# A change to a kernel

A Trainium2 kernel in Tile for eight cores. Each change is traced through the code before it is run; then its result is given, and at the end why.

## The inputs

From the reference program:

~~~python
kernel_name = 'mk_adj_resnorm_d1_adj_r2_9131c3'
_drawn_inputs = setup_float32
def setup_float32(seed: int=0):
    np.random.seed(seed)
    _w = jnp.asarray
    def _rec_inputs():
        import jax
        import jax.numpy as jnp
        _gk = jax.random.key(0)
        x = -0.0005963 + 1.001 * jax.random.normal(jax.random.fold_in(_gk, 1), (2048, 256), jnp.float32)
        _a = jax.random.bernoulli(jax.random.fold_in(_gk, 2), 0.00390625, (2048, 2048))
        _af = _a.astype(jnp.float32)
        adj = _af
        return (x, adj)
    x, adj = _rec_inputs()
    def _L0_gnn_setup():
        import jax, jax.numpy as jnp
        import numpy as np
        N = 3072
        D_IN = 256
        D_OUT = 256
        DENSITY = 0.005
        key = jax.random.key(0)
        ks = jax.random.split(key, 12)
        x = jax.random.normal(ks[0], (N, D_IN), dtype=jnp.float32)
        adj_a = (jax.random.uniform(ks[1], (N, N)) < DENSITY).astype(jnp.float32)
        adj_b = (jax.random.uniform(ks[2], (N, N)) < DENSITY).astype(jnp.float32)
        W_sa = jax.random.normal(ks[3], (D_IN, D_OUT), dtype=jnp.float32) * (1.414 / np.sqrt(D_IN + D_OUT))
        a_sa = jax.random.normal(ks[4], (1, 2 * D_OUT), dtype=jnp.float32) * (1.414 / np.sqrt(1 + 2 * D_OUT))
        stdv = 1.0 / np.sqrt(D_OUT)
        W_gcnb = jax.random.uniform(ks[5], (D_IN, D_OUT), minval=-stdv, maxval=stdv, dtype=jnp.float32)
        b_gcnb = jax.random.uniform(ks[6], (D_OUT,), minval=-stdv, maxval=stdv, dtype=jnp.float32)
        s = 1.0 / np.sqrt(2 * D_IN)
        Wa = jax.random.uniform(ks[7], (1, 2 * D_IN), minval=-s, maxval=s, dtype=jnp.float32)
        ba = jax.random.uniform(ks[8], (1,), minval=-s, maxval=s, dtype=jnp.float32)
        Wb = jax.random.uniform(ks[9], (1, 2 * D_IN), minval=-s, maxval=s, dtype=jnp.float32)
        bb = jax.random.uniform(ks[10], (1,), minval=-s, maxval=s, dtype=jnp.float32)
        return {'x': x, 'adj_a': adj_a, 'adj_b': adj_b, 'W_sa': W_sa, 'a_sa': a_sa, 'W_gcnb': W_gcnb, 'b_gcnb': b_gcnb, 'Wa': Wa, 'ba': ba, 'Wb': Wb, 'bb': bb}
    _L0_gnn_all = _L0_gnn_setup()
    _L0_gnn_in = {k: v for k, v in _L0_gnn_all.items() if k in ('W_sa', 'a_sa', 'W_gcnb', 'b_gcnb', 'Wa', 'ba', 'Wb', 'bb')}
    del _L0_gnn_all
    return {'x': x, 'adj': adj, 'L0_gnn_W_sa': _L0_gnn_in['W_sa'], 'L0_gnn_a_sa': _L0_gnn_in['a_sa'], 'L0_gnn_W_gcnb': _L0_gnn_in['W_gcnb'], 'L0_gnn_b_gcnb': _L0_gnn_in['b_gcnb'], 'L0_gnn_Wa': _L0_gnn_in['Wa'], 'L0_gnn_ba': _L0_gnn_in['ba'], 'L0_gnn_Wb': _L0_gnn_in['Wb'], 'L0_gnn_bb': _L0_gnn_in['bb']}
def setup_float32(seed=0):
    import zlib
    import numpy as np
    out = dict(_drawn_inputs(seed))
    spreads = {}
    factors = {'L0_gnn_a_sa': 2.762, 'L0_gnn_b_gcnb': 8.0, 'L0_gnn_Wa': 2.769}
    for name, (base, spread) in spreads.items():
        noise = np.random.default_rng([zlib.crc32(name.encode()), seed]).standard_normal(out[name].shape)
        drawn = base * np.exp(spread * noise) if base else spread * noise
        out[name] = jnp.asarray(drawn.astype(out[name].dtype))
    for name, factor in factors.items():
        out[name] = (out[name] * factor).astype(out[name].dtype)
    return out
def setup_inputs():
    return {k: jnp.asarray(v).astype(jnp.bfloat16) for k, v in setup_float32(0).items()}
~~~

## The kernel

This version passes the check below.

~~~python
import concourse.bass as bass
import concourse.tile as tile
from concourse import mybir
from concourse.libnrt import PhysicalAddress, get_dma_mask_from_physical, logical_to_physical_core_id
from concourse.masks import make_identity
F32 = mybir.dt.float32
BF = mybir.dt.bfloat16
ALU = mybir.AluOpType
ACTF = mybir.ActivationFunctionType
ENG = mybir.EngineType
GROUPS = [list(range(8))]
GS = 258
HS = 258
def input_shard_spec():
    return {
        "adj": (("core_a", "core_b", "hbm"), None),
        "x": (("core_a", "core_b", "hbm"), None),
    }
def kernel(tc, ins, outs):
    nc = tc.nc
    x, adj = ins["x"], ins["adj"]
    W, a = ins["L0_gnn_W_sa"], ins["L0_gnn_a_sa"]
    Wg, bg = ins["L0_gnn_W_gcnb"], ins["L0_gnn_b_gcnb"]
    Wa, ba, Wb, bb = ins["L0_gnn_Wa"], ins["L0_gnn_ba"], ins["L0_gnn_Wb"], ins["L0_gnn_bb"]
    out = outs[0]
    with (
        tc.sbuf_pool(name="const", bufs=1) as cp,
        tc.sbuf_pool(name="work", bufs=2) as wp,
        tc.psum_pool(name="ps_tr", bufs=2) as ptr,
        tc.psum_pool(name="ps_acc", bufs=1) as pacc,
        tc.manual_schedule(engines={ENG.PE, ENG.SP, ENG.Activation, ENG.DVE, ENG.Pool}),
    ):
        xo = cp.tile([128, 2, 256], BF, name="xo")
        W_sb = cp.tile([128, 2, 256], BF, name="W_sb")
        Wg_sb = cp.tile([128, 2, 256], BF, name="Wg_sb")
        adj_sb = [[cp.tile([128, 1024], BF, name=f"adj{t}{g}") for g in range(2)] for t in range(2)]
        a_row = cp.tile([1, 512], BF, name="a_row")
        wrow = cp.tile([8, 128], BF, name="wrow")
        brow = cp.tile([1, 258], BF, name="brow")
        adj_v = adj.rearrange("(p t) (g j) -> t g p j", t=2, g=2)
        nc.gpsimd.dma_start(out=a_row[:], in_=a[:, :])
        nc.gpsimd.dma_start(out=wrow[0:4, :], in_=Wa.rearrange("o (h f) -> (o h) f", h=4))
        nc.sync.dma_start(out=xo[:], in_=x.rearrange("(p t) d -> p t d", t=2))
        nc.sync.dma_start(out=W_sb[:], in_=W.rearrange("(k p) o -> p k o", p=128))
        nc.sync.dma_start(out=Wg_sb[:], in_=Wg.rearrange("(k p) o -> p k o", p=128))
        for t in range(2):
            for g in range(2):
                nc.sync.dma_start(out=adj_sb[t][g][:], in_=adj_v[t, g])
        wu = cp.tile([128, 128], BF, name="wu")
        nc.vector.memset(wu[:], 0.0)
        mhalf = cp.tile([128, 1], F32, name="mhalf")
        nc.vector.memset(mhalf[:], -0.5)
        ones = cp.tile([1, 128], BF, name="ones")
        nc.vector.memset(ones[:], 1.0)
        ident = cp.tile([128, 128], BF, name="ident")
        make_identity(nc, ident[:])
        nc.gpsimd.dma_start(out=wrow[4:8, :], in_=Wb.rearrange("o (h f) -> (o h) f", h=4))
        warm = cp.tile([128, 1], F32, name="warm")
        nc.scalar.activation(out=warm[:], in_=mhalf[:], func=ACTF.Exp)
        my_g = [cp.tile([128, GS], BF, name=f"my_g{t}") for t in range(2)]
        my_h = [cp.tile([128, HS], BF, name=f"my_h{t}") for t in range(2)]
        my_s = cp.tile([128, 2], F32, name="my_s")
        all_s = cp.tile([128, 8, 2], F32, name="all_s")
        all_g = [cp.tile([128, 8, GS], BF, name=f"all_g{t}") for t in range(2)]
        all_h = [cp.tile([128, 8, HS], BF, name=f"all_h{t}") for t in range(2)]
        y_all = [cp.tile([128, 8, 256], BF, name=f"y_all{t}") for t in range(2)]
        for t in range(2):
            nc.vector.memset(my_h[t][:, 256:HS], 0.0)
        wu_ps = pacc.tile([128, 128], F32, name="U0")
        def busy(n):
            for _ in range(n):
                nc.tensor.matmul(wu_ps[:], lhsT=wu[:], rhs=wu[:], start=True, stop=True)
        busy(19)
        with tc.collective(
            replica_groups=GROUPS,
            shared_outs=[t[:] for t in (all_s, *all_g, *all_h, *y_all)],
            sems=8,
        ) as cc:
            def spread(sem, every, mine, pattern="R p d -> S p R d"):
                inc = cc.remote_dma_broadcast_einops(every, mine, remote_sem=cc.sems[sem], repeat=pattern)
                cc.wait_inc(cc.sems[sem], inc, acquire=[every])
            def to_rank0(pieces, before):
                for arm in tc.SwitchCoreId([ENG.Pool, ENG.SP, ENG.DVE]):
                    rank = arm.logical % 8
                    chip = arm.logical - rank
                    def phys(lg):
                        return logical_to_physical_core_id(lg, arm.node_id_4, trn_type="TRN2")
                    root = phys(chip)
                    for (t, ps, sem), ahead in zip(pieces, before):
                        if ahead:
                            ahead()
                        if rank:
                            pa = PhysicalAddress.from_phys(root, node_id=arm.node_id_4)
                            cc.remote_dma(
                                y_all[t][ps, rank, :], y_all[t][ps, 0, :], remote_sem=cc.sems[sem], pid=pa.pnc,
                                routing_id=pa.rid, dma_engine_mask=get_dma_mask_from_physical(arm.pa.phys, root))
                        else:
                            inc = sum(get_dma_mask_from_physical(phys(chip + r), root).bit_count() for r in range(1, 8))
                            cc.wait_inc(cc.sems[sem], inc, acquire=[y_all[t][ps]])
                            nc.sync.dma_start(out=out.rearrange("(r p t) d -> t p r d", r=8, t=2)[t][ps], in_=y_all[t][ps])
            xoT = [cp.tile([128, 2, 128], BF, name=f"xoT{k}") for k in range(2)]
            aB = [pacc.tile([128, 256], F32, name=n) for n in ("U1", "misc")]
            def spread_a(l):
                nc.tensor.matmul(aB[l][:], lhsT=ones[:], rhs=a_row[:, l * 256 : (l + 1) * 256], start=True, stop=True)
            for k in range(2):
                ps = ptr.tile([128, 2, 128], BF, name="aT_ps")
                for t in range(2):
                    nc.tensor.transpose(ps[:, t, :], xo[:, t, k * 128 : (k + 1) * 128], ident[:])
                nc.scalar.copy(out=xoT[k][:], in_=ps[:])
            spread_a(1)
            spread_a(0)
            wT = pacc.tile([128, 2, 2, 2], BF, name="tps")
            nc.tensor.transpose(wT[:].rearrange("p l h k -> p (l h k)"), wrow[:], ident[0:8, 0:8])
            busy(1)
            w32 = cp.tile([128, 2, 2], F32, name="w32")
            junk = [cp.tile([128, 256], F32, name=f"junk{k}") for k in range(2)]
            def fold_a(l, k):
                nc.vector.scalar_tensor_tensor(
                    out=junk[k][:], in0=W_sb[:, k, :], scalar=1.0, in1=aB[l][:],
                    op0=ALU.mult, op1=ALU.mult, accum_out=w32[:, k, l : l + 1],
                )
            for k in range(2):
                fold_a(1, k)
            cols = cp.tile([128, 2, 2, 3], BF, name="cols")
            nc.vector.tensor_copy(out=cols[:, 0, :, 2:3], in_=w32[:, :, 1:2])
            nc.vector.tensor_copy(out=cols[:, :, :, 0:2].rearrange("p h k l -> p l h k"), in_=wT[:])
            fold_a(0, 0)
            G = [pacc.tile([128, 260], F32, name=f"G{t}") for t in range(2)]
            U = [pacc.tile([128, 260], F32, name=f"U{t}") for t in range(2)]
            def own(ps, t, cols, first=True, ks=(0, 1)):
                for k in ks:
                    nc.tensor.matmul(ps, lhsT=xoT[k][:, t, :], rhs=cols[:, k, :],
                                     start=(first and k == 0), stop=(k == 1), skip_group_check=True)
            own(G[0][:, 0:256], 0, Wg_sb)
            nc.scalar.copy(out=my_g[0][:, 0:256], in_=G[0][:, 0:256])
            own(G[1][:, 0:256], 1, Wg_sb, ks=(0,))
            rows = ptr.tile([128, 2, 3], F32, name="aT_ps")
            for t in range(2):
                own(rows[:, t], t, cols[:, 0], first=(t == 0))
            nc.vector.tensor_scalar(out=my_s[:], in0=rows[:, :, 2], scalar1=-0.99, scalar2=None, op0=ALU.mult)
            spread(7, all_s[:], my_s[:])
            for t in range(2):
                nc.vector.tensor_copy(out=my_g[t][:, 256:258], in_=rows[:, t, 0:2])
            spread(0, all_g[0][:], my_g[0][:])
            own(G[1][:, 0:256], 1, Wg_sb, ks=(1,))
            nc.scalar.copy(out=my_g[1][:, 0:256], in_=G[1][:, 0:256])
            spread(1, all_g[1][:], my_g[1][:])
            own(U[0][:, 0:256], 0, W_sb)
            fold_a(0, 1)
            own(U[1][:, 0:256], 1, W_sb)
            q = cp.tile([128, 2, 1], F32, name="q")
            nc.scalar.activation(out=q[:, :, 0], in_=my_s[:], func=ACTF.Exp, scale=0.01 / 0.99)
            wlB = cp.tile([128, 2, 128], BF, name="wlB")
            nc.vector.tensor_copy(out=wlB[:], in_=w32[:, :, 0:1].to_broadcast([128, 2, 128]))
            for t in range(2):
                nc.vector.tensor_copy(out=my_h[t][:, 256:257], in_=q[:, t])
                nc.scalar.activation(out=my_h[t][:, 0:256], in_=U[t][:, 0:256], func=ACTF.Copy, scale=q[:, t])
                spread(2 + t, all_h[t][:], my_h[t][:])
            nc.gpsimd.dma_start(out=brow[:, 0:256], in_=bg.rearrange("(o f) -> o f", o=1))
            nc.gpsimd.dma_start(out=brow[:, 256:257], in_=ba.rearrange("(o f) -> o f", o=1))
            nc.gpsimd.dma_start(out=brow[:, 257:258], in_=bb.rearrange("(o f) -> o f", o=1))
            aT = [[cp.tile([128, 2, 4, 128], BF, name=f"aT{t}{g}") for g in range(2)] for t in range(2)]
            eT = [[cp.tile([128, 2, 4, 128], BF, name=f"eT{t}{g}") for g in range(2)] for t in range(2)]
            E1 = [cp.tile([128, 2, 4, 2, 128], BF, name=f"E{g}") for g in range(2)]
            def transposes(t, g):
                ps = (ptr if t == 0 else pacc).tile([128, 2, 4, 128], BF, name="aT_ps" if t == 0 else f"U{g}")
                for b in range(2):
                    for r in range(4):
                        nc.tensor.transpose(
                            ps[:, b, r, :],
                            adj_sb[t][g][:, r * 256 : (r + 1) * 256].rearrange("p (q b) -> p b q", b=2)[:, b, :],
                            ident[:])
                nc.vector.tensor_copy(out=aT[t][g][:], in_=ps[:])
            transposes(0, 0)
            slB = pacc.tile([128, 260], F32, name="misc")
            for k in range(2):
                nc.tensor.matmul(slB[:, 0:256], lhsT=wlB[:, k], rhs=xoT[k][:].rearrange("p t i -> p (t i)"),
                                 start=(k == 0), stop=(k == 1), skip_group_check=True)
            for t in range(2):
                own(slB[:, 256 + t : 257 + t], t, wlB[:, :, 0:1], False)
            transposes(0, 1)
            Gs = [pacc.tile([128, 260], F32, name=f"G{t}") for t in range(2)]
            transposes(1, 0)
            transposes(1, 1)
            for t in range(2):
                nc.tensor.matmul(Gs[t][:, 0:258], lhsT=ones[:], rhs=brow[:], start=True, stop=False, skip_group_check=True)
            for t in range(2):
                own(Gs[t][:, 256:258], t, cols[:, 1, :, 0:2], False)
            el = cp.tile([128, 2], F32, name="el")
            nc.scalar.activation(out=el[:], in_=slB[:, 256:258], func=ACTF.Exp, scale=0.01)
            eps = cp.tile([128, 2], F32, name="eps")
            nc.vector.tensor_scalar(out=eps[:], in0=el[:], scalar1=1e-5, scalar2=None, op0=ALU.mult)
            def bound(g, b, rs):
                for r4 in rs:
                    nc.scalar.activation(out=E1[g][:, b, r4].rearrange("p t i -> p (t i)"), in_=slB[:, 0:256],
                                         func=ACTF.Exp, scale=-0.99, bias=all_s[:, g * 4 + r4, b : b + 1])
            mk = [[cp.tile([128, 2, 4, 128], BF, name=f"mk{t}{g}") for g in range(2)] for t in range(2)]
            def mask(t, g):
                nc.vector.tensor_scalar(out=mk[t][g][:], in0=aT[t][g][:], scalar1=0.0, scalar2=None, op0=ALU.not_equal)
            def weights(t, g, b=slice(0, 2)):
                nc.vector.tensor_tensor(
                    out=eT[t][g][:, b].rearrange("p b r i -> p (b r) i"), in0=mk[t][g][:, b].rearrange("p b r i -> p (b r) i"),
                    in1=E1[g][:, b, :, t, :].rearrange("p b r i -> p (b r) i"), op=ALU.min)
            Us = [(pacc.tile([128, 129], F32, name=f"U{t}"), ptr.tile([128, 128], F32, name="aT_ps")) for t in range(2)]
            def agg(t, b, g):
                for r4 in range(4):
                    nc.tensor.matmul(Gs[t][:, 0:258], lhsT=aT[t][g][:, b, r4, :], rhs=all_g[b][:, g * 4 + r4, 0:258],
                                     start=False, stop=(b == 1 and g == 1 and r4 == 3), skip_group_check=True)
            def attend(t, g, part):
                ps, sl = Us[t][part], (slice(128, 257), slice(0, 128))[part]
                for b in range(2):
                    for r4 in range(4):
                        nc.tensor.matmul(ps[:], lhsT=eT[t][g][:, b, r4, :], rhs=all_h[b][:, g * 4 + r4, sl],
                                         start=(g == 0 and b == 0 and r4 == 0), stop=(g == 1 and b == 1 and r4 == 3))
            att = cp.tile([128, 2, 2], F32, name="att")
            iatt = cp.tile([128, 2, 2], F32, name="iatt")
            zg = [cp.tile([128, 256], F32, name=f"zg{t}") for t in range(2)]
            def gate():
                for t in range(2):
                    nc.scalar.activation(out=att[:, t], in_=Gs[t][:, 256:258], func=ACTF.Tanh, scale=0.5)
                nc.vector.tensor_scalar(out=att[:], in0=att[:], scalar1=0.5, scalar2=0.5, op0=ALU.mult, op1=ALU.add)
                nc.vector.tensor_scalar(out=iatt[:, 1], in0=att[:, :, 0], scalar1=1e-30, scalar2=None, op0=ALU.max)
                nc.vector.reciprocal(out=iatt[:, 0], in_=iatt[:, 1])
                nc.vector.tensor_tensor(out=iatt[:, 1], in0=iatt[:, 0], in1=eps[:], op=ALU.mult)
                for t in range(2):
                    nc.scalar.activation(out=zg[t][:], in_=Gs[t][:, 0:256], func=ACTF.Copy, scale=att[:, t, 1:2])
            hs = [slice(128, 256), slice(0, 128)]
            z = [cp.tile([128, 256], F32, name=f"z{t}") for t in range(2)]
            th = [cp.tile([128, 256], F32, name=f"th{t}") for t in range(2)]
            y = [cp.tile([128, 256], F32, name=f"y{t}") for t in range(2)]
            den = [cp.tile([128, 2], F32, name=f"den{t}") for t in range(2)]
            st = [cp.tile([128, 2, 6], F32, name=f"st{t}") for t in range(2)]
            mv = [cp.tile([128, 2], F32, name=f"mv{t}") for t in range(2)]
            ve = [cp.tile([128, 1], F32, name=f"ve{t}") for t in range(2)]
            rstd = [cp.tile([128, 1], F32, name=f"rstd{t}") for t in range(2)]
            def steps(t):
                def norm():
                    nc.vector.tensor_scalar(out=den[t][:, 0:1], in0=Us[t][0][:, 128:129], scalar1=iatt[:, 0, t : t + 1],
                                            scalar2=iatt[:, 1, t : t + 1], op0=ALU.mult, op1=ALU.add)
                def inv():
                    nc.vector.reciprocal(out=den[t][:, 1:2], in_=den[t][:, 0:1])
                def comb(h):
                    s = hs[h]
                    nc.vector.scalar_tensor_tensor(out=z[t][:, s], in0=Us[t][h][:, 0:128], scalar=den[t][:, 1:2],
                                                   in1=zg[t][:, s], op0=ALU.mult, op1=ALU.add)
                    nc.scalar.activation(out=th[t][:, s], in_=z[t][:, s], func=ACTF.Tanh, scale=0.5)
                def resid(s):
                    nc.vector.scalar_tensor_tensor(out=y[t][:, s], in0=th[t][:, s], scalar=0.5, in1=xo[:, t, s],
                                                   op0=ALU.mult, op1=ALU.add)
                def stats(h):
                    nc.vector.bn_stats(out=st[t][:, h, :], in_=y[t][:, hs[h]])
                def aggr():
                    nc.vector.bn_aggr(out=mv[t][:], in_=st[t][:])
                def root():
                    nc.vector.tensor_scalar(out=ve[t][:], in0=mv[t][:, 1:2], scalar1=1e-5, scalar2=None, op0=ALU.add)
                def power():
                    nc.gpsimd.tensor_tensor(out=rstd[t][:], in0=ve[t][:], in1=mhalf[:], op=ALU.pow)
                def emit():
                    nc.vector.tensor_scalar(out=y_all[t][:, 0, :], in0=y[t][:], scalar1=mv[t][:, 0:1],
                                            scalar2=rstd[t][:], op0=ALU.subtract, op1=ALU.mult)
                return {"norm": norm, "inv": inv, "z0": lambda: comb(0), "z1": lambda: comb(1),
                        "y0": lambda: resid(hs[0]), "y1": lambda: resid(hs[1]),
                        "s0": lambda: stats(0), "s1": lambda: stats(1), "aggr": aggr, "root": root, "power": power, "emit": emit}
            def finish():
                f = [steps(t) for t in range(2)]
                for step in ("0norm 0inv 0z0 0z1 1norm 0y0 1inv 0y1 1z0 0s0 0s1 0aggr 1z1 0root 0power 1y0 1y1 0emit 1s0 1s1 "
                             "1aggr 1root").split():
                    f[int(step[0])][step[1:]]()
                def last():
                    f[1]["power"]()
                    f[1]["emit"]()
                to_rank0([(0, slice(0, 128), 4), (1, slice(0, 64), 5), (1, slice(64, 128), 6)], [None, last, None])
            for g in range(2):
                for t in range(2):
                    mask(t, g)
            bound(0, 0, range(4))
            bound(0, 1, range(4))
            for b in range(2):
                for t in range(2):
                    for g in range(2):
                        agg(t, b, g)
            weights(0, 0)
            weights(1, 0)
            bound(1, 0, range(4))
            for t in range(2):
                weights(t, 1, slice(0, 1))
            bound(1, 1, range(4))
            for t in range(2):
                weights(t, 1, slice(1, 2))
            gate()
            for t in range(2):
                for g in range(2):
                    for part in range(2):
                        attend(t, g, part)
            finish()
~~~

## The check

Each version is built for the chip and then run in the instruction-level simulator with its race detector on. The run must end, and the outputs must be finite and agree with the reference within bounds. A version can fail by a data race, a semaphore race, a deadlock, NaN or inf, wrong values, a read of memory that it has not written, or a refusal by the build. The simulator fills memory that was never written with NaN and refuses most reads of bytes that still belong to an earlier tile. Tile gives a tile its slot at its first write; tiles of one tag take their slots in the order in which the code first writes them, while other ready work may be reordered; a deadlock over slots is found when the kernel is built.

## Change 1, to the kernel above

~~~diff
--- before.py
+++ after.py
@@ -46,6 +46,11 @@
         for t in range(2):
             for g in range(2):
                 nc.sync.dma_start(out=adj_sb[t][g][:], in_=adj_v[t, g])
+                if (t, g) == (0, 0):
+                    nc.sync.dma_start(out=wrow[4:8, :], in_=Wb.rearrange("o (h f) -> (o h) f", h=4))
+        nc.sync.dma_start(out=brow[:, 0:256], in_=bg.rearrange("(o f) -> o f", o=1))
+        nc.sync.dma_start(out=brow[:, 256:257], in_=ba.rearrange("(o f) -> o f", o=1))
+        nc.sync.dma_start(out=brow[:, 257:258], in_=bb.rearrange("(o f) -> o f", o=1))
         wu = cp.tile([128, 128], BF, name="wu")
         nc.vector.memset(wu[:], 0.0)
         mhalf = cp.tile([128, 1], F32, name="mhalf")
@@ -54,7 +59,6 @@
         nc.vector.memset(ones[:], 1.0)
         ident = cp.tile([128, 128], BF, name="ident")
         make_identity(nc, ident[:])
-        nc.gpsimd.dma_start(out=wrow[4:8, :], in_=Wb.rearrange("o (h f) -> (o h) f", h=4))
         warm = cp.tile([128, 1], F32, name="warm")
         nc.scalar.activation(out=warm[:], in_=mhalf[:], func=ACTF.Exp)
         my_g = [cp.tile([128, GS], BF, name=f"my_g{t}") for t in range(2)]
@@ -109,9 +113,6 @@
                 nc.scalar.copy(out=xoT[k][:], in_=ps[:])
             spread_a(1)
             spread_a(0)
-            wT = pacc.tile([128, 2, 2, 2], BF, name="tps")
-            nc.tensor.transpose(wT[:].rearrange("p l h k -> p (l h k)"), wrow[:], ident[0:8, 0:8])
-            busy(1)
             w32 = cp.tile([128, 2, 2], F32, name="w32")
             junk = [cp.tile([128, 256], F32, name=f"junk{k}") for k in range(2)]
             def fold_a(l, k):
@@ -119,21 +120,23 @@
                     out=junk[k][:], in0=W_sb[:, k, :], scalar=1.0, in1=aB[l][:],
                     op0=ALU.mult, op1=ALU.mult, accum_out=w32[:, k, l : l + 1],
                 )
-            for k in range(2):
-                fold_a(1, k)
-            cols = cp.tile([128, 2, 2, 3], BF, name="cols")
-            nc.vector.tensor_copy(out=cols[:, 0, :, 2:3], in_=w32[:, :, 1:2])
-            nc.vector.tensor_copy(out=cols[:, :, :, 0:2].rearrange("p h k l -> p l h k"), in_=wT[:])
-            fold_a(0, 0)
             G = [pacc.tile([128, 260], F32, name=f"G{t}") for t in range(2)]
             U = [pacc.tile([128, 260], F32, name=f"U{t}") for t in range(2)]
-            def own(ps, t, cols, first=True, ks=(0, 1)):
-                for k in ks:
+            def own(ps, t, cols, first=True):
+                for k in range(2):
                     nc.tensor.matmul(ps, lhsT=xoT[k][:, t, :], rhs=cols[:, k, :],
                                      start=(first and k == 0), stop=(k == 1), skip_group_check=True)
             own(G[0][:, 0:256], 0, Wg_sb)
             nc.scalar.copy(out=my_g[0][:, 0:256], in_=G[0][:, 0:256])
-            own(G[1][:, 0:256], 1, Wg_sb, ks=(0,))
+            for k in range(2):
+                fold_a(1, k)
+            cols = cp.tile([128, 2, 2, 3], BF, name="cols")
+            nc.vector.tensor_copy(out=cols[:, 0, :, 2:3], in_=w32[:, :, 1:2])
+            wT = pacc.tile([128, 2, 2, 2], BF, name="tps")
+            nc.tensor.transpose(wT[:].rearrange("p l h k -> p (l h k)"), wrow[:], ident[0:8, 0:8])
+            nc.vector.tensor_copy(out=cols[:, :, :, 0:2].rearrange("p h k l -> p l h k"), in_=wT[:])
+            own(G[1][:, 0:256], 1, Wg_sb)
+            nc.scalar.copy(out=my_g[1][:, 0:256], in_=G[1][:, 0:256])
             rows = ptr.tile([128, 2, 3], F32, name="aT_ps")
             for t in range(2):
                 own(rows[:, t], t, cols[:, 0], first=(t == 0))
@@ -141,24 +144,19 @@
             spread(7, all_s[:], my_s[:])
             for t in range(2):
                 nc.vector.tensor_copy(out=my_g[t][:, 256:258], in_=rows[:, t, 0:2])
-            spread(0, all_g[0][:], my_g[0][:])
-            own(G[1][:, 0:256], 1, Wg_sb, ks=(1,))
-            nc.scalar.copy(out=my_g[1][:, 0:256], in_=G[1][:, 0:256])
-            spread(1, all_g[1][:], my_g[1][:])
-            own(U[0][:, 0:256], 0, W_sb)
-            fold_a(0, 1)
-            own(U[1][:, 0:256], 1, W_sb)
+                spread(t, all_g[t][:], my_g[t][:])
+            for k in range(2):
+                fold_a(0, k)
+            wlB = cp.tile([128, 2, 128], BF, name="wlB")
+            nc.vector.tensor_copy(out=wlB[:], in_=w32[:, :, 0:1].to_broadcast([128, 2, 128]))
             q = cp.tile([128, 2, 1], F32, name="q")
             nc.scalar.activation(out=q[:, :, 0], in_=my_s[:], func=ACTF.Exp, scale=0.01 / 0.99)
-            wlB = cp.tile([128, 2, 128], BF, name="wlB")
-            nc.vector.tensor_copy(out=wlB[:], in_=w32[:, :, 0:1].to_broadcast([128, 2, 128]))
-            for t in range(2):
+            def own_h(t):
+                own(U[t][:, 0:256], t, W_sb)
+                nc.scalar.activation(out=my_h[t][:, 0:256], in_=U[t][:, 0:256], func=ACTF.Copy, scale=q[:, t])
+            def send_h(t):
                 nc.vector.tensor_copy(out=my_h[t][:, 256:257], in_=q[:, t])
-                nc.scalar.activation(out=my_h[t][:, 0:256], in_=U[t][:, 0:256], func=ACTF.Copy, scale=q[:, t])
                 spread(2 + t, all_h[t][:], my_h[t][:])
-            nc.gpsimd.dma_start(out=brow[:, 0:256], in_=bg.rearrange("(o f) -> o f", o=1))
-            nc.gpsimd.dma_start(out=brow[:, 256:257], in_=ba.rearrange("(o f) -> o f", o=1))
-            nc.gpsimd.dma_start(out=brow[:, 257:258], in_=bb.rearrange("(o f) -> o f", o=1))
             aT = [[cp.tile([128, 2, 4, 128], BF, name=f"aT{t}{g}") for g in range(2)] for t in range(2)]
             eT = [[cp.tile([128, 2, 4, 128], BF, name=f"eT{t}{g}") for g in range(2)] for t in range(2)]
             E1 = [cp.tile([128, 2, 4, 2, 128], BF, name=f"E{g}") for g in range(2)]
@@ -171,14 +169,18 @@
                             adj_sb[t][g][:, r * 256 : (r + 1) * 256].rearrange("p (q b) -> p b q", b=2)[:, b, :],
                             ident[:])
                 nc.vector.tensor_copy(out=aT[t][g][:], in_=ps[:])
+            own_h(0)
             transposes(0, 0)
+            send_h(0)
+            transposes(0, 1)
+            own_h(1)
+            send_h(1)
             slB = pacc.tile([128, 260], F32, name="misc")
             for k in range(2):
                 nc.tensor.matmul(slB[:, 0:256], lhsT=wlB[:, k], rhs=xoT[k][:].rearrange("p t i -> p (t i)"),
                                  start=(k == 0), stop=(k == 1), skip_group_check=True)
             for t in range(2):
                 own(slB[:, 256 + t : 257 + t], t, wlB[:, :, 0:1], False)
-            transposes(0, 1)
             Gs = [pacc.tile([128, 260], F32, name=f"G{t}") for t in range(2)]
             transposes(1, 0)
             transposes(1, 1)
@@ -206,9 +208,9 @@
                 for r4 in range(4):
                     nc.tensor.matmul(Gs[t][:, 0:258], lhsT=aT[t][g][:, b, r4, :], rhs=all_g[b][:, g * 4 + r4, 0:258],
                                      start=False, stop=(b == 1 and g == 1 and r4 == 3), skip_group_check=True)
-            def attend(t, g, part):
+            def attend(t, b, part):
                 ps, sl = Us[t][part], (slice(128, 257), slice(0, 128))[part]
-                for b in range(2):
+                for g in range(2):
                     for r4 in range(4):
                         nc.tensor.matmul(ps[:], lhsT=eT[t][g][:, b, r4, :], rhs=all_h[b][:, g * 4 + r4, sl],
                                          start=(g == 0 and b == 0 and r4 == 0), stop=(g == 1 and b == 1 and r4 == 3))
@@ -273,23 +275,20 @@
             for g in range(2):
                 for t in range(2):
                     mask(t, g)
-            bound(0, 0, range(4))
-            bound(0, 1, range(4))
+            for b in range(2):
+                for g in range(2):
+                    bound(g, b, range(4))
             for b in range(2):
                 for t in range(2):
                     for g in range(2):
                         agg(t, b, g)
-            weights(0, 0)
-            weights(1, 0)
-            bound(1, 0, range(4))
-            for t in range(2):
-                weights(t, 1, slice(0, 1))
-            bound(1, 1, range(4))
-            for t in range(2):
-                weights(t, 1, slice(1, 2))
+            for b in range(2):
+                for g in range(2):
+                    for t in range(2):
+                        weights(t, g, slice(b, b + 1))
             gate()
             for t in range(2):
-                for g in range(2):
+                for b in range(2):
                     for part in range(2):
-                        attend(t, g, part)
+                        attend(t, b, part)
             finish()
~~~

### Trace

1. The hunks in order.
 - Loads: `wrow[4:8, :]` and the three `brow` pieces move from the `nc.gpsimd` queue to `nc.sync`.
 - The `wT` transpose (tag `tps`) moves behind `own(G[0]...)`; `busy(1)` goes.
 - `own` loses `ks`. `fold_a(1, k)` and the `cols` copies move behind G[0], and G[1] becomes one group before `rows`.
 - `spread(0)` and `spread(1)` share one loop. Both `fold_a(0, k)` follow it, then `wlB` and `q`.
 - The h block becomes `own_h` and `send_h`, placed around `transposes(0, 0)` and `transposes(0, 1)`; tags U0, U1, aT_ps and misc are affected.
 - `attend` takes b as its argument and loops over g. `bound` and `weights` are reordered with b outermost.

2. Names and loads. `brow` and `wrow` are created above the load loop, so the moved DMAs name existing tiles. `wrow[0:4]` comes from Pool and `wrow[4:8]` from SP: disjoint partitions. The transpose reads `wrow[:]`, so Tile's dependency tracking gives it waits on both writers. The `brow` pieces cover columns 0:256, 256 and 257, all 258 that `rhs=brow[:]` reads. No cast occurs (bfloat16 on both sides), so a DMA issued from SP is legal. Could the 2-byte writes at columns 256 and 257 harm each other? The Trainium skill's DMA page says transfers under 512 B do a read-modify-write, but its lost-write warning concerns accumulating DMAs, and these are plain copies to disjoint bytes. Each destination element is named once, and the `Gs` matmul waits on all three.

3. PSUM slots. `pacc` has U0, U1, misc, tps, G0, G1, which is six banks. `ptr` has two aT_ps slots, giving 8 in all, unchanged.
 - aT_ps write order: xoT k=0 (slot 0), k=1 (slot 1), `rows` (0), `transposes(0, 0)` (1), `transposes(0, 1)` (0), `Us[0][1]` (1), `Us[1][1]` (0).
 - `rows` waits for the ACT copy of k=0. `transposes(0, 1)` waits for the `my_s` and `my_g` reads, which stand earlier on DVE.
 - `transposes(0, 0)` needs only the ACT copy of k=1.

4. Tag U1: `aB[0]`, then `U[1]`, then `transposes(1, 1)`, then `Us[1][0]`. `U[1]` is first written in `own_h(1)`. Could its PE write wait for a DVE read queued behind work that needs that same PE instruction? Readers of `aB[0]` are `fold_a(0, 0)` and `fold_a(0, 1)`, both on DVE before the copies of `transposes(0, 0)` and `transposes(0, 1)`. They need `spread_a(0)`, very early on PE. No cycle forms.

5. Tag U0: `wu_ps` (never read), then `U[0]` in `own_h(0)`, then `transposes(1, 0)`, whose slot needs the ACT read of `U[0]` with `scale=q[:, t]`. That read waits for `q`, then `my_s`, then `rows`, all earlier on PE. The last trip, `Us[0][0]`, needs only the DVE copy of `transposes(1, 0)`. Tag misc: `aB[1]` is read by `fold_a(1, k)`, long before `slB`; this order is closed as well.

6. The new head, engine by engine.
 - PE: G[0] group, `wT` transpose, G[1] group, `rows`.
 - DVE: `fold_a(1, 0)`, `fold_a(1, 1)`, copy to `cols[:, 0, :, 2:3]`, copy from `wT`, `my_s`.
 - ACT: `my_g[0]` copy, `my_g[1]` copy, then `q`.
 DVE waits on the `wT` transpose, which waits only on loads and `ident`. PE `rows` waits on `cols`. Nothing on PE before `rows` waits on DVE beyond the early `wu`, `ones` memsets. The chain is acyclic.

7. Contents of `cols`: [128, 2, 2, 3]. `cols[:, 0]` gets column 2 from `w32[:, :, 1:2]`, written by both `fold_a(1, k)`, and columns 0:2 from `wT`. `cols[:, 1, :, 2]` is never written; is it read? `own(Gs[t][:, 256:258], t, cols[:, 1, :, 0:2], False)` takes 0:2 only. For `wlB`, `w32[:, :, 0:1]` needs both `fold_a(0, k)`; they now stand directly above. Reusing `junk[k]` is a DVE write after a DVE write that Tile tracks.

8. Accumulation bits. G[1] is now k=0 start, k=1 add, uninterrupted. In `rows`, t=0 k=0 has start and clears the bank's bits; t=0 k=1 adds to columns 0:3; t=1 k=0 without start finds columns 3:6 clear and overwrites; k=1 adds. `slB` starts at k=0 over 0:256, and columns 256 and 257 follow without start and overwrite first. `Gs` starts with all 258 columns from the bias matmul, so later matmuls add.

9. Sends. `spread(0)` reads `my_g[0]`: columns 0:256 from ACT, 256:258 from the DVE copy just above. `spread(1)` in the second trip has the ACT copy of G[1] above it. `send_h(0)` follows `own_h(0)`; column 256 is copied from `q`, column 257 comes from the memset. `send_h(1)` likewise. Do semaphores change? The indices stay 7, 0, 1, 2, 3, one use each, in the same order on every rank; the moved code adds no second increment source. The internals of the broadcast are not printed. Pool loses its four moved loads, which neither wait on nor feed a send.

10. `attend(t, b, part)`. For t=0: b=0 part 0 runs g=0 r4=0..3 then g=1 r4=0..3; start is true only at g=0, b=0, r4=0. Then part 1 starts in its own bank. For b=1, part 0 has no start and adds; stop comes at g=1, r4=3. Each of the four tiles gets 16 matmuls, one start, one stop. Parts interleave, but `Us[t][0]` (U tag) and `Us[t][1]` (aT_ps) lie in different banks, so no start clears another's bits.

11. `bound` and `weights`. `bound(g, b)` runs (0,0), (1,0), (0,1), (1,1), 16 activations covering all of E1. `weights(t, g, slice(b, b + 1))` makes eight calls covering each eT[t][g] half; in0 and in1 are both [128, 4, 128] after the rearrange. `mk` is complete beforehand. Every SBUF input starts at partition 0, so the quadrant hang does not arise. `gate` on DVE follows the weights, and its `Gs` input needs `agg`, which needs no weights.

12. Weighing. No fault was found. The riskiest new accesses are `U[1]` over `aB[0]`, closed by both `fold_a(0, k)` preceding `own_h(1)` on an independent chain, and the reordered `attend`, closed by its single `start=(g == 0 and b == 0 and r4 == 0)` per bank. The arithmetic is the same up to summation order. The forecast is a pass, with residual doubt on the unprinted broadcast and wait placement.

Verdict before the run: it passes the check (chance of passing: 90 in 100).

### Result

The version passed the check.

## Why change 1 passed

A near version read memory that it had not written, or went out of bounds:

~~~text
concourse.bass_interp.WorkerFailure: Worker process crashed during simulation: 1 (exit code 1), 2 (exit code 1), 4 (exit code 1), 5 (exit code 1)
Worker 1 raised RuntimeError: Attempt to read data for sbuf tensor my_h1_147 (id: 24) accessed memory that's partially uninitialized
(The other workers' errors are in this exception's `raised`, and on stderr.)
~~~

From that version to this one:

~~~diff
--- before.py
+++ after.py
@@ -172,8 +172,8 @@
             own_h(0)
             transposes(0, 0)
-            for t in range(2):
-                send_h(t)
+            send_h(0)
             transposes(0, 1)
             own_h(1)
+            send_h(1)
             slB = pacc.tile([128, 260], F32, name="misc")
             for k in range(2):
~~~

The order of writer and send for `my_h` could most easily have broken. The change splits the old loop into `own_h(t)`, which writes columns 0:256 by `nc.scalar.activation(out=my_h[t][:, 0:256], ...)`, and `send_h(t)`, which copies column 256 and calls `spread(2 + t, all_h[t][:], my_h[t][:])`. Column 257 comes from the early memset.

The rule comes from the code and the message: a send reads all 258 columns, so their writers must stand before it in the program. Dependency tracking orders a read only behind writes already traced. Here `own_h(1)` stands directly above `send_h(1)`, and `own_h(0)` stands above `send_h(0)`.

The near version ran `for t in range(2):` over `send_h(t)` before `own_h(1)`. At t=1 only columns 256 and 257 of `my_h[1]` existed, so 256 columns were unwritten. The message fits: "sbuf tensor my_h1_147" is "partially uninitialized". The message names no instruction, but the `spread(3, ...)` broadcast is the only reader of that tile in the code. The kernel before the change was protected by having the copy, the activation and the `spread` in one loop body. The near version was not run on a chip.

The trace in hindsight. The forecast was right. Step 9 decided it: "`send_h(0)` follows `own_h(0)`" and "`send_h(1)` likewise".

One clause of step 9 is false: the four moved loads "neither wait on nor feed a send". The `wrow[4:8, :]` load feeds `wT`, then `cols`, then `rows`, then columns 256:258 of `my_g[t]`, which `spread(t, ...)` sends. The three `brow` loads feed the bias matmul into `Gs`, then `gate` and the `y` tiles, and so the `y_all` rows that `cc.remote_dma` sends to rank 0; the clause is false for all four loads. Tracked dependencies order both chains, so nothing breaks.

Step 5 says that `q`, `my_s` and `rows` are "all earlier on PE"; only `rows` is on PE, while `q` is an ACT activation and `my_s` a DVE operation. The order it describes is still free of cycles.

Step 12 named `U[1]` and `attend` as riskiest; the near version's failure lay at `my_h[1]`. The doubt over the unprinted broadcast and its wait is settled for the simulator only.

To carry over. When a loop that computes and sends a buffer is split into a compute helper and a send helper, check for each index that every column of the sent tile has its writer above the send in the program.
